# A change to a kernel

A Trainium2 kernel in Tile. Each change is traced through the code before it is run; then its result is given, and at the end why.

## The inputs

From the reference program:

~~~python
kernel_name = 'mk_adaln_ffn_d1_seqx_r4_50c2d7'
_drawn_inputs = setup_inputs
def setup_inputs(seed: int=0):
    np.random.seed(seed)
    _w = jnp.asarray
    def _rec_inputs():
        import jax
        import jax.numpy as jnp
        _rk = jax.random.key(seed)
        x = -1.394e-06 + 0.9999 * jax.random.normal(jax.random.fold_in(_rk, 1), (16, 256, 512), jnp.float32)
        _lenS = 256 - jax.random.randint(jax.random.fold_in(_rk, 7), (16,), 0, max(1, 256 // 4) + 1, jnp.int32)
        _lenS2 = 256 - jax.random.randint(jax.random.fold_in(_rk, 8), (16,), 0, max(1, 256 // 4) + 1, jnp.int32)
        cond_2048 = -0.00499425 + 1.0058 * jax.random.normal(jax.random.fold_in(_rk, 11), (16, 512), jnp.float32)
        return (x, cond_2048)
    x, cond_2048 = _rec_inputs()
    def _L0_cond_setup():
        import jax, jax.numpy as jnp
        import numpy as np
        B, T, D = (16, 128, 512)
        key = jax.random.key(seed)
        k0, k1, k2, k3 = jax.random.split(key, 4)
        scale = 1.0 / np.sqrt(D)
        return {'initial_state': jax.random.normal(k0, (B, D), jnp.float32), 'inputs': jax.random.normal(k1, (B, T, D), jnp.float32), 'W_ih': jax.random.normal(k2, (D, 3 * D), jnp.float32) * scale, 'W_hh': jax.random.normal(k3, (D, 3 * D), jnp.float32) * scale, 'b_ih': jnp.zeros((3 * D,), jnp.float32), 'b_hh': jnp.zeros((3 * D,), jnp.float32)}
    _L0_cond_all = _L0_cond_setup()
    _L0_cond_in = {k: v for k, v in _L0_cond_all.items() if k in ('W_ih', 'W_hh', 'b_ih', 'b_hh')}
    del _L0_cond_all
    def _L0_ffn_setup():
        import jax, jax.numpy as jnp
        import numpy as np
        NUM_EXPERTS = 16
        C = 1.0
        key = jax.random.key(seed)
        k1, k2, k3 = jax.random.split(key, 3)
        b, s, h = (4, 512, 512)
        return {'x': jax.random.normal(k1, (b, s, h), dtype=jnp.float32), 'router_w': jax.random.normal(k2, (h, NUM_EXPERTS), dtype=jnp.float32) * 0.02, 'router_b': jnp.zeros((NUM_EXPERTS,), dtype=jnp.float32), 'expert_w': jax.random.normal(k3, (h, h), dtype=jnp.float32) * 0.02, 'expert_b': jnp.zeros((h,), dtype=jnp.float32)}
    _L0_ffn_all = _L0_ffn_setup()
    _L0_ffn_in = {k: v for k, v in _L0_ffn_all.items() if k in ('router_w', 'router_b', 'expert_w', 'expert_b')}
    del _L0_ffn_all
    return {'x': x, 'cond_2048': cond_2048, 'L0_cond_W_ih': _L0_cond_in['W_ih'], 'L0_cond_W_hh': _L0_cond_in['W_hh'], 'L0_cond_b_ih': _L0_cond_in['b_ih'], 'L0_cond_b_hh': _L0_cond_in['b_hh'], 'L0_ffn_router_w': _L0_ffn_in['router_w'], 'L0_ffn_router_b': _L0_ffn_in['router_b'], 'L0_ffn_expert_w': _L0_ffn_in['expert_w'], 'L0_ffn_expert_b': _L0_ffn_in['expert_b']}
def setup_inputs(seed=0):
    import zlib
    import numpy as np
    out = dict(_drawn_inputs(seed))
    spreads = {'L0_cond_b_ih': (0.0, 0.8),
     'L0_cond_b_hh': (0.0, 0.8),
     'L0_ffn_router_b': (0.0, 0.8),
     'L0_ffn_expert_b': (0.0, 0.718)}
    factors = {'cond_2048': 8.0, 'L0_cond_W_hh': 4.561, 'L0_ffn_router_w': 3.627}
    for name, (base, spread) in spreads.items():
        noise = np.random.default_rng([zlib.crc32(name.encode()), seed]).standard_normal(out[name].shape)
        drawn = base * np.exp(spread * noise) if base else spread * noise
        out[name] = jnp.asarray(drawn.astype(out[name].dtype))
    for name, factor in factors.items():
        out[name] = (out[name] * factor).astype(out[name].dtype)
    return out
~~~

## The kernel

This version passes the check below.

~~~python
from contextlib import ExitStack
import concourse.bass as bass
import concourse.tile as tile
from concourse import mybir
from concourse.masks import make_identity
from concourse._compat import with_exitstack
F32 = mybir.dt.float32
BF16 = mybir.dt.bfloat16
F16 = mybir.dt.float16
I32 = mybir.dt.int32
AF = mybir.ActivationFunctionType
ALU = mybir.AluOpType
AX = mybir.AxisListType
@with_exitstack
def kernel_body(
    ctx: ExitStack,
    tc: tile.TileContext,
    x: bass.AP,
    cond: bass.AP,
    w_ih: bass.AP,
    w_hh: bass.AP,
    b_ih: bass.AP,
    b_hh: bass.AP,
    router_w: bass.AP,
    router_b: bass.AP,
    expert_w: bass.AP,
    expert_b: bass.AP,
    out: bass.AP,
):
    nc = tc.nc
    B, T, D = x.shape
    E = router_w.shape[1]
    P = 128
    QD = 32
    KC = D // P
    TG = P // B
    NG = T // TG
    TOPK = min(B * T // E, B * T)
    const = ctx.enter_context(tc.tile_pool(name="const", bufs=1))
    xs = const.tile([P, NG, D], F32, name="xs")
    ht = const.tile([P, NG, KC, P], F32, name="ht")
    HD = D // 2
    ewr = const.tile([P, KC, E + D], F32, name="ewr")
    lg = const.tile([P, E, NG], F32, name="lg")
    eb = const.tile([P, D], F32, name="eb")
    tot = const.tile([P, NG], F32, name="tot")
    QG = NG * E // P
    GH = P // E
    NQ = T // 4
    N_EARLY = 10
    ident = const.tile([P, P], F32, name="ident")
    same_f = const.tile([P, P], F32, name="same_f")
    same_h = const.tile([P, P], F16, name="same_h")
    row_of = const.tile([P, GH], F32, name="row_of")
    ones_b = const.tile([P, B], F32, name="ones_b")
    zero = xs[:, NG - 1, D - P // 2 :].bitcast(BF16)
    nc.gpsimd.memset(zero, 0.0)
    make_identity(nc, ident)
    def make_masks():
        nc.gpsimd.memset(ones_b, 1.0)
        shift = GH.bit_length() - 1
        at = xs[:, 10, 0:3].bitcast(I32)
        nc.gpsimd.iota(at[:, 0:1], pattern=[[0, 1]], base=0, channel_multiplier=1)
        nc.vector.tensor_single_scalar(at[:, 1:2], at[:, 0:1], shift, ALU.logical_shift_right)
        nc.vector.tensor_single_scalar(at[:, 2:3], at[:, 0:1], GH - 1, ALU.bitwise_and)
        at_f = xs[:, 11, 0:3]
        nc.vector.tensor_copy(at_f, at)
        to_i = xs[:, 11, P : 3 * P].bitcast(I32).rearrange("p (o e h) -> p o e h", o=2, h=GH)
        nc.gpsimd.iota(to_i[:, 0, :, :], pattern=[[1, E], [0, GH]], base=0, channel_multiplier=0)
        nc.gpsimd.iota(to_i[:, 1, :, :], pattern=[[0, E], [1, GH]], base=0, channel_multiplier=0)
        to = xs[:, 10, P : 3 * P].rearrange("p (o n) -> p o n", o=2)
        nc.vector.tensor_copy(to, to_i.rearrange("p o e h -> p o (e h)"))
        nc.vector.tensor_scalar(same_f, to[:, 0, :], at_f[:, 1:2], None, ALU.is_equal)
        nc.vector.tensor_copy(same_h, same_f)
        nc.vector.tensor_scalar(row_of, to[:, 1, 0:GH], at_f[:, 2:3], None, ALU.is_equal)
    def begin_sums(bank):
        n = bank.shape[-1]
        nc.tensor.matmul(
            bank, zero, zero[:, 0:E].unsqueeze(1).to_broadcast([P, n // E, E]), start=True, stop=True
        )
    early_groups = list(range(N_EARLY))
    late_groups = [g for g in range(NG) if g not in early_groups]
    AHEAD = 6
    RING = NG - 5
    def wide(g):
        return ht[:, g, :, :].rearrange("p k d -> p (k d)")
    ps_m = ctx.enter_context(tc.tile_pool(name="ps_m", bufs=2, space=bass.MemoryType.PSUM))
    def late_part(g, pe, k, cols):
        for j in range(KC):
            q = slice(QD * j, QD * (j + 1))
            nc.tensor.matmul(
                pe[q, cols],
                ht[:, g, k, q],
                ewr[:, k, E:][:, cols],
                start=False,
                stop=(k == KC - 1),
                tile_position=(0, QD * j),
                skip_group_check=True,
            )
    whole, halves_d = slice(0, D), [slice(0, HD), slice(HD, D)]
    quarters = [slice(P * i, P * (i + 1)) for i in range(KC)]
    late_items = [(g, whole) for g in late_groups[:-1]] + [(late_groups[-1], half) for half in halves_d]
    late = []
    late_sums = {}
    late_done = []
    gated = []
    def late_begin(pool):
        g, cols = late_items[len(late_done) + len(late)]
        pe = pool.tile([P, D], F32, name="pe", tag="pe")
        nc.scalar.copy(pe[:, cols], eb[:, cols])
        late.append(pe)
    def late_parts():
        for i, (g, cols) in enumerate(late_items):
            pe = late[0]
            for k in range(KC):
                for part in [cols] if gated or cols != whole else quarters:
                    late_part(g, pe, k, part)
                    if k == KC - 1 and part.stop == cols.stop:
                        if i + 2 < len(late_items):
                            late_begin(ps_m if (i + 2) % 6 < 2 else late_pool[0])
                        late.pop(0)
                        late_done.append((g, cols))
                        if gated:
                            late_sums[g, cols.start] = pe
                        else:
                            nc.scalar.copy(wide(g), pe)
                    yield
    late_pool = []
    parts = late_parts()
    def expert_for(n):
        for _ in range(n):
            next(parts, None)
    with (
        tc.tile_pool(name="wts", bufs=1) as wts,
        tc.tile_pool(name="xa", bufs=1) as xap,
        tc.tile_pool(name="xT", bufs=2) as xtp,
        tc.tile_pool(name="gates", bufs=1) as gp,
        tc.tile_pool(name="states", bufs=1) as sp,
        tc.tile_pool(name="ps_g", bufs=1, space=bass.MemoryType.PSUM) as ps_g,
    ):
        hs = sp.tile([P, KC, 2 * TG + 1, B], F32, name="hs")
        def slot(s):
            return 1 + (s - 1) % (2 * TG) if s else 0
        wih = wts.tile([P, KC, 3, D], F32, name="wih")
        whh = wts.tile([P, KC, 3, D], F32, name="whh")
        bias = wts.tile([P, 4, P], F32, name="bias")
        ring = xs[:, RING:, :].rearrange("p g d -> p (g d)")[:, 0 : AHEAD * 3 * P].rearrange(
            "p (s g d) -> p s g d", g=3, d=P
        )
        W2 = 3 * D // 2
        C2 = 3 * P // 2
        spare = xs[:, RING:, :].rearrange("p g d -> p (g d)")[:, AHEAD * 3 * P : AHEAD * 3 * P + C2]
        t_flat = xs[:, RING - 9 : RING, :].rearrange("p g d -> p (g d)").rearrange(
            "p (t k n) -> p t k n", t=3, n=W2
        )
        t1, t2, nt4 = (t_flat[:, i] for i in range(3))
        sums = xs[:, RING - 10, :].rearrange("p (i m n) -> p i m n", i=4, m=2)
        rb = wts.tile([P, E], F32, name="rb")
        b_raw = xs[0:2, 3:6, :]
        b_n = xs[0:1, 6, :]
        c0 = xs[0:B, 7, :]
        ones = wts.tile([2, QD], F32, name="ones")
        nc.vector.memset(ones, 1.0)
        r_bank, n_bank, z_bank, x_bank0, x_bank1, l_bank = banks = [
            ps_g.tile([P, D], F32, name=f"gates{i}") for i in range(6)
        ]
        rr, hn, zz = ([bank[:, P * i : P * (i + 1)] for i in range(2)] for bank in (r_bank, n_bank, z_bank))
        lgt = l_bank[:, 0:P]
        def quadrant(j, m=QD):
            return slice(QD * j, QD * j + m)
        def columns(ap, j):
            return ap.rearrange("p (c j i) -> p j c i", j=KC, i=QD)[:, j]
        xT = {}
        def load_xa(g, xa, j, qs):
            for o in range(2):
                q = QD * j + B * o
                qs[o].dma_start(
                    out=xa[q : q + B],
                    in_=x[:, g * TG + o : (g + 1) * TG : 2, j * P : (j + 1) * P],
                )
        def load_x(g, j, s):
            cols = slice(j * P, (j + 1) * P)
            nc.gpsimd.tensor_copy(xs[0:1, g, cols][:, 0:1], hs[0:1, 0, slot(s), 0:1])
            nc.sync.dma_start(out=xs[:, g, cols], in_=x[:, g * TG : (g + 1) * TG, cols])
        def new_xa():
            return xap.tile([P, TG // 2, P], F32, name="xa")
        def turn_x(g, xa, pairs=slice(0, TG // 2)):
            if g not in xT:
                xT[g] = xtp.tile([P, TG // 2, P], F32, name="xt")
            nc.vector.transpose(
                xT[g][:, pairs, :].rearrange("p q (c r) -> p q c r", c=KC),
                xa[:, pairs, :].rearrange("p q (i c) -> p q c i", c=KC),
            )
        queues = (nc.sync, nc.scalar)
        ET = mybir.EngineType
        dummy = gp.tile([1, 1], F32, name="dummy")
        with tc.manual_schedule(engines={ET.SP, ET.Activation, ET.Pool}):
            def load_gate(gate, queue):
                queue.dma_start(
                    out=whh[:, :, gate, :],
                    in_=w_hh[:, gate * D : (gate + 1) * D].rearrange("(c p) n -> p c n", c=KC),
                )
            def load_k(k, queue):
                queue.dma_start(
                    out=wih[:, k].rearrange("p g d -> p (g d)"),
                    in_=w_ih.rearrange("(p c) n -> p c n", c=KC)[:, k, :],
                )
            nc.gpsimd.dma_start(out=c0, in_=cond)
            nc.sync.dma_start(out=xs[:, 0, :], in_=x[:, 0:TG, :])
            load_k(0, nc.scalar)
            load_k(1, nc.sync)
            load_k(2, nc.scalar)
            load_k(3, nc.sync)
            load_gate(0, nc.scalar)
            load_gate(2, nc.sync)
            load_gate(1, nc.scalar)
            nc.sync.dma_start(out=xs[:, 1, :], in_=x[:, TG : 2 * TG, :])
            nc.scalar.activation(dummy, ones[0:1, 0:1], AF.Sigmoid)
            for dst, src in (
                (b_raw[0:1], b_ih.rearrange("(o g d) -> o g d", o=1, d=D)),
                (b_raw[1:2], b_hh.rearrange("(o g d) -> o g d", o=1, d=D)),
                (b_n, b_hh[2 * D :].rearrange("(o d) -> o d", o=1)),
            ):
                nc.gpsimd.dma_start(out=dst, in_=src)
            nc.sync.dma_start(out=ewr[:, :, E:], in_=expert_w.rearrange("(c p) n -> p c n", c=KC))
            nc.sync.dma_start(out=ewr[:, :, 0:E], in_=router_w.rearrange("(c p) n -> p c n", c=KC))
            nc.gpsimd.dma_start(out=rb, in_=router_b.rearrange("(o e) -> o e", o=1).to_broadcast([P, E]))
            nc.sync.dma_start(out=eb, in_=expert_b.rearrange("(o d) -> o d", o=1).to_broadcast([P, D]))
        def biases(bank):
            for i, rows in enumerate((b_raw[:, 0, :], b_raw[:, 1, :], b_raw[0:1, 2, :], b_n)):
                for j in range(KC):
                    nc.tensor.matmul(
                        bank[quadrant(j), P * i : P * (i + 1)],
                        ones[0 : rows.shape[0]],
                        columns(rows, j),
                        start=False,
                        stop=True,
                        tile_position=(0, QD * j),
                        skip_group_check=True,
                    )
        turned = gp.tile([P, P], F32, name="nT")
        def of_step(ap, odd):
            return ap.rearrange("p (c q b) -> p c q b", q=2, b=B)[:, :, odd, :]
        def gather(g, k):
            n = TG - 1 if g == NG - 1 else TG
            at = slot(g * TG + 1)
            nc.scalar.copy(
                ht[:, g, k, :].rearrange("p (b t) -> p b t", t=TG)[:, :, 0:n],
                hs[:, k, at : at + n, :].rearrange("p t b -> p b t"),
            )
        def logits(pl, ks, groups=range(KC), t=slice(0, TG)):
            by_t = lambda ap: ap.rearrange("p (b t) -> p b t", t=TG)[:, :, t]
            for k in ks:
                for g in groups:
                    q = quadrant(g % KC, E)
                    n = slice(0, P) if t == slice(0, TG) else None
                    nc.tensor.matmul(
                        pl[q, n] if n else by_t(pl[q]),
                        ewr[:, k, 0:E],
                        ht[:, g, k, n] if n else by_t(ht[:, g, k, :]),
                        start=False,
                        stop=(k == KC - 1),
                        tile_position=(0, QD * (g % KC)),
                        skip_group_check=True,
                    )
        def last_logits(pl):
            j = KC - 1
            for k in range(KC):
                nc.tensor.matmul(
                    pl[quadrant(j, E)].rearrange("p (b t) -> p b t", t=TG)[:, :, TG - 1],
                    ewr[:, k, 0:E],
                    hs[:, k, slot(T), :],
                    start=False,
                    stop=(k == KC - 1),
                    tile_position=(0, QD * j),
                    skip_group_check=True,
                )
                if k == KC // 2 - 1:
                    expert_for(1)
        def less_max(h, pl):
            l = gp.tile([P, KC, QD], F32, name="l")
            nc.vector.transpose(l.rearrange("p c e -> p (c e)"), pl)
            nc.vector.tensor_tensor(
                l[:, :, 0:E], l[:, :, 0:E], rb.unsqueeze(1).to_broadcast([P, KC, E]), ALU.add
            )
            mx = gp.tile([P, KC], F32, name="mx")
            nc.vector.tensor_reduce(mx, l[:, :, 0:E], AX.X, ALU.max)
            nc.vector.tensor_tensor(
                lg[:, :, KC * h : KC * (h + 1)],
                l[:, :, 0:E].rearrange("p c e -> p e c"),
                mx.unsqueeze(1).to_broadcast([P, E, KC]),
                ALU.subtract,
            )
        def softmax(gs, stage):
            w = lg[:, :, gs]
            if stage == 0:
                nc.scalar.activation(w, w, AF.Exp)
            elif stage == 1:
                nc.vector.tensor_reduce(tot[:, gs], w.rearrange("p e g -> p g e"), AX.X, ALU.add)
            elif stage == 2:
                nc.vector.reciprocal(tot[:, gs], tot[:, gs])
            else:
                n = gs.stop - gs.start
                nc.vector.tensor_tensor(w, w, tot[:, gs].unsqueeze(1).to_broadcast([P, E, n]), ALU.mult)
        pes = {}
        def expert_begin(g):
            pes[g] = ps_m.tile([P, D], F32, name="pe", tag="pe")
            nc.scalar.copy(pes[g], eb)
        def expert(g, k, cols):
            for j in range(KC):
                nc.tensor.matmul(
                    pes[g][quadrant(j), cols],
                    ht[:, g, k, quadrant(j)],
                    ewr[:, k, E:][:, cols],
                    start=False,
                    stop=(k == KC - 1),
                    tile_position=(0, QD * j),
                    skip_group_check=True,
                )
        def expert_done(g, half):
            d = slice(HD * half, HD * (half + 1))
            nc.vector.tensor_copy(wide(g)[:, d], pes[g][:, d])
        def preset_first(p):
            nc.scalar.copy(rr[p % 2], ring[:, p % AHEAD, 0, :])
        def preset_rest(p):
            nc.scalar.copy(hn[p % 2], bias[:, 3, :])
            if p % (KC * TG // 2) == TG + 1:
                nc.scalar.copy(
                    lgt.rearrange("p (c e) -> p c e", e=QD),
                    zero.rearrange("p (c e) -> p c e", c=KC),
                )
            nc.scalar.copy(zz[p % 2], ring[:, p % AHEAD, 1, :])
        def x_part(p, k, bank, gates=slice(0, 3), start=True):
            g, pair = divmod(p, TG // 2)
            lhs = xT[g][:, pair, QD * k : QD * (k + 1)]
            at = slice(P * gates.start, P * gates.stop)
            for j in range(KC):
                nc.tensor.matmul(
                    bank[quadrant(j), at],
                    lhs,
                    columns(wih[:, k, gates, :].rearrange("p g d -> p (g d)"), j),
                    start=start and k == 0,
                    stop=(k == KC - 1),
                    tile_position=(0, QD * j),
                    skip_group_check=True,
                )
        def x_done(p, bank):
            nc.vector.tensor_tensor(
                ring[:, p % AHEAD, :, :], bank[:, 0 : 3 * P].rearrange("p (g d) -> p g d", d=P), bias[:, 0:3, :], ALU.add
            )
        low, high = slice(0, W2), slice(W2, 2 * W2)
        flat = lambda k: wih[:, k].rearrange("p g d -> p (g d)")
        bias_f = bias.rearrange("p i d -> p (i d)")
        c_sum, b_sum = (x_bank0[:, C2 * i : C2 * (i + 1)] for i in range(2))
        a_sum, d_sum = (x_bank1[:, C2 * i : C2 * (i + 1)] for i in range(2))
        e_sum = l_bank[:, P : P + C2]
        def mixes(part):
            b11, b12 = (wih[:, 0:2].rearrange("p k g d -> p k (g d)")[:, :, cols] for cols in (low, high))
            b21, b22 = (wih[:, 2:4].rearrange("p k g d -> p k (g d)")[:, :, cols] for cols in (low, high))
            dst, one, other = ((t1, b12, b11), (t2, b22, t1), (nt4, b21, t2), (b12, b22, b12))[part]
            nc.gpsimd.tensor_tensor(dst, one, other, ALU.subtract)
        def x_sums(g):
            of = xT[g].rearrange("p (m o) d -> p m o d", o=2)
            a11, a12, a21, a22 = (of[:, :, o, P // 2 * h : P // 2 * (h + 1)] for o in range(2) for h in range(2))
            s1, s2, s3, s4 = (sums[:, i] for i in range(4))
            nc.vector.tensor_tensor(s1, a21, a22, ALU.add)
            nc.vector.tensor_tensor(s2, s1, a11, ALU.subtract)
            nc.vector.tensor_tensor(s3, a11, a21, ALU.subtract)
            nc.vector.tensor_tensor(s4, a12, s2, ALU.subtract)
        def x_of(quad, o, h):
            g, m = divmod(quad, 2)
            return xT[g][:, 2 * m + o, P // 2 * h : P // 2 * (h + 1)]
        def x_product(i, quad):
            s_of = lambda n: sums[:, n - 1, quad % 2]
            at = lambda h, cols: [flat(2 * h + k)[:, cols] for k in range(2)]
            of = lambda t: [t[:, k] for k in range(2)]
            dst, lhs, rows = {
                1: lambda: (a_sum, x_of(quad, 0, 0), at(0, low)),
                2: lambda: (a_sum, x_of(quad, 0, 1), at(1, low)),
                3: lambda: (c_sum, s_of(4), at(1, high)),
                4: lambda: (d_sum, x_of(quad, 1, 1), of(nt4)),
                5: lambda: (e_sum, s_of(1), of(t1)),
                6: lambda: (b_sum, s_of(2), of(t2)),
                7: lambda: (b_sum, s_of(3), at(0, high)),
            }[i]()
            for k in range(2):
                for j in range(KC):
                    nc.tensor.matmul(
                        dst[quadrant(j)],
                        lhs[:, QD * k : QD * (k + 1)],
                        columns(rows[k], j),
                        start=False,
                        stop=(k == 1),
                        tile_position=(0, QD * j),
                        skip_group_check=True,
                    )
        def ring_of(quad, o, at=0):
            return ring[:, (2 * quad + o) % AHEAD].rearrange("p g d -> p (g d)")[:, at : at + C2]
        def x_rest(quad):
            one, two = (ring_of(quad, o, C2) for o in range(2))
            nc.vector.tensor_tensor(two, b_sum, one, ALU.add)
            nc.vector.tensor_tensor(one, c_sum, one, ALU.add)
        def h_part(s, gate, ks):
            p, odd = divmod(s, 2)
            m = QD if odd else B
            dst, gate_ = {"r": (rr[p % 2], 0), "z": (zz[p % 2], 1), "n": (hn[p % 2], 2)}[gate]
            for k in ks:
                lhs = hs[:, k, slot(s) - odd : slot(s) + 1, :].rearrange("p t b -> p (t b)")
                for j in range(KC):
                    nc.tensor.matmul(
                        dst[quadrant(j, m)],
                        lhs,
                        columns(whh[:, k, gate_, :], j),
                        start=False,
                        stop=(k == KC - 1),
                        tile_position=(0, QD * j),
                        skip_group_check=True,
                    )
        idles = [ps_m.tile([P, D], F32, name="idle", tag="pe") for _ in range(2)]
        def keep_clock(n, banks=idles):
            for i in range(n):
                begin_sums(banks[i % len(banks)])
        with tc.manual_schedule(engines={ET.PE, ET.Activation, ET.DVE, ET.Pool}):
            make_masks()
            for bank in banks:
                begin_sums(bank)
            keep_clock(8)
            held = (r_bank, n_bank, z_bank, x_bank0, x_bank1)
            def spread_x(g, bank):
                xT[g] = xtp.tile([P, TG // 2, P], F32, name="xt")
                for c in range(KC):
                    nc.tensor.transpose(bank[:, P * c : P * (c + 1)], xs[:, g, c::KC], ident)
                for q in range(TG // 2):
                    to = xT[g][:, q, :].rearrange("p (c o b) -> p c o b", c=KC, b=B)
                    nc.vector.tensor_copy(
                        to, bank.rearrange("p (c b t) -> p c t b", c=KC, t=TG)[:, :, 2 * q : 2 * q + 2, :]
                    )
            spread_x(0, idles[0])
            keep_clock(2, (idles[1],))
            for k in range(KC):
                for p in range(KC):
                    x_part(p, k, held[p], start=False)
                if k == 1:
                    mixes(0)
                elif k == 3:
                    for part in range(1, 4):
                        mixes(part)
                if k == 1:
                    for c in range(KC):
                        nc.tensor.transpose(
                            idles[1][:, B * c : B * (c + 1)], c0[:, P * c : P * (c + 1)], ident[0:B, 0:B]
                        )
                    nc.vector.tensor_copy(
                        hs[:, :, 0, :], idles[1][:, 0 : KC * B].rearrange("p (k b) -> p k b", b=B)
                    )
                elif k == 2:
                    biases(l_bank)
                    nc.vector.tensor_copy(bias, l_bank.rearrange("p (g d) -> p g d", d=P))
            spread_x(1, idles[0])
            nc.scalar.copy(a_sum, bias_f[:, 0:C2])
            nc.vector.tensor_tensor(spare, bias_f[:, C2 : 2 * C2], bias_f[:, 0:C2], ALU.subtract)
            for p in range(KC):
                x_done(p, held[p])
                if p == 0:
                    preset_first(0)
                elif p == 2:
                    preset_rest(0)
            x_sums(1)
            keep_clock(2)
        first, second = range(KC // 2), range(KC // 2, KC)
        with tc.manual_schedule(engines={ET.PE, ET.Activation, ET.DVE, ET.Pool, ET.SP}):
            seen = gp.tile([1, 8], F32, name="seen")
            units = [
                (g, k, cols)
                for g in early_groups
                for cols in (slice(0, 3 * P), slice(3 * P, D))
                for k in range(KC)
            ]
            due = 0
            done = []
            copied = 0
            for s in range(T):
                p, odd = divmod(s, 2)
                g, c = divmod(s, TG)
                for ks in (first, second):
                    h_part(s, "r", ks)
                    h_part(s, "n", ks)
                h_part(s, "z", range(KC))
                q4, quad = s % 4, s // 4 + 2
                r = gp.tile([P, P], F32, name=f"r{odd}")
                nc.scalar.activation(r, rr[p % 2], AF.Sigmoid)
                if not odd and p < T // 2 - 1:
                    preset_first(p + 1)
                nc.vector.tensor_copy(seen[0:1, s % 8 : s % 8 + 1], r[0:1, 0:1])
                late_four = q4 == 0 and 2 < quad <= NQ
                if late_four:
                    x_product(4, quad - 1)
                if quad < NQ:
                    for i in ((1,), (2, 5), (6,), (7, 3))[q4]:
                        x_product(i, quad)
                apart = g > KC and g % KC == 1 and c in (2, 6)
                if apart:
                    logits(lgt, (c // 2 - 1, c // 2) if c == 2 else (2, 3), range(g - 5, g - 1))
                elif s > 2 * TG:
                    if quad < NQ:
                        due += 3 if q4 == 2 else 0
                    else:
                        due += 3 if late_four else 6
                while units and units[0][0] in pes:
                    g_, k, cols = units[0]
                    n = (cols.stop - cols.start) // P
                    if n > due:
                        break
                    due -= n
                    units.pop(0)
                    expert(g_, k, cols)
                    if (k, cols.stop) == (KC - 1, D):
                        done += [(g_, 0), (g_, 1)]
                if s == T - 2:
                    logits(lgt, range(KC), range(NG - KC, NG - 1))
                if s == T - 1:
                    logits(lgt, range(KC), range(NG - 1, NG), slice(0, TG - 1))
                if s >= T - 2:
                    expert_for(4)
                halves = [
                    (half, slice(QD * ks[0], QD * (ks[-1] + 1)), slice(ks[0], ks[-1] + 1))
                    for half, ks in enumerate((first, second))
                ]
                t, nT, zT = (
                    [gp.tile([P, P // 2], F32, name=f"{name}{half}") for half in range(2)]
                    for name in (f"t{odd}", "nT", "zT")
                )
                u, v = (
                    [gp.tile([P, KC // 2, B], F32, name=f"{name}{half}") for half in range(2)]
                    for name in ("u", "v")
                )
                zs = [gp.tile([P, P // 2], F32, name=f"zs{odd}{half}") for half in range(2)]
                for half, cols, ks in halves:
                    nc.vector.tensor_tensor(t[half], r[:, cols], hn[p % 2][:, cols], ALU.mult)
                for half, cols, ks in halves:
                    nc.vector.tensor_tensor(t[half], t[half], ring[:, p % AHEAD, 2, cols], ALU.add)
                for half, cols, ks in halves:
                    nc.scalar.activation(t[half], t[half], AF.Tanh)
                    nc.scalar.activation(zs[half], zz[p % 2][:, cols], AF.Sigmoid)
                if not odd and p < T // 2 - 1:
                    preset_rest(p + 1)
                if late_four:
                    nc.scalar.copy(ring_of(quad - 1, 1), d_sum)
                if quad < NQ:
                    if q4 == 0:
                        nc.scalar.copy(b_sum, a_sum)
                        nc.scalar.copy(e_sum, spare)
                    elif q4 == 1:
                        nc.scalar.copy(ring_of(quad, 0), a_sum)
                        nc.scalar.copy(a_sum, bias_f[:, 0:C2])
                    elif q4 == 2:
                        nc.scalar.copy(c_sum, b_sum)
                        nc.scalar.copy(ring_of(quad, 0, C2), e_sum)
                    else:
                        nc.scalar.copy(d_sum, b_sum)
                if g == NG - 1:
                    if c < KC:
                        gather(g - 1, c)
                elif g and c % 2:
                    gather(g - 1, c // 2)
                if (
                    len(pes) < N_EARLY
                    and len(pes) - copied <= (1 if units and units[0][0] in pes else 0)
                    and (q4 == 2 or quad >= NQ)
                    and s >= TG
                    and (not pes or units[0][0] not in pes or units[0][2].start)
                ):
                    expert_begin(len(pes))
                def turn_n(half):
                    nc.vector.transpose(nT[half], t[half])
                def turn_z(half):
                    nc.vector.transpose(zT[half], zs[half])
                def less_n(half):
                    nc.vector.tensor_tensor(
                        u[half], hs[:, halves[half][2], slot(s), :], of_step(nT[half], odd), ALU.subtract
                    )
                def by_z(half):
                    nc.vector.tensor_tensor(v[half], u[half], of_step(zT[half], odd), ALU.mult)
                def plus_n(half):
                    nc.vector.tensor_tensor(
                        hs[:, halves[half][2], slot(s + 1), :], v[half], of_step(nT[half], odd), ALU.add
                    )
                for f, half in (
                    (turn_n, 0), (turn_z, 0), (less_n, 0), (turn_n, 1), (by_z, 0),
                    (turn_z, 1), (plus_n, 0), (less_n, 1), (by_z, 1), (plus_n, 1),
                ):
                    f(half)
                if q4 == 3 and quad < NQ:
                    x_rest(quad)
                if apart and c == 6:
                    less_max(g // KC - 1, lgt)
                if done and s > 6 * TG and (c in (1, 2, 4) or quad >= NQ):
                    g_, half = done.pop(0)
                    expert_done(g_, half)
                    copied += half
                if c == 0 and 0 < g < NG - 1:
                    x_sums(g + 1)
                elif c in (5, 6) and g + 2 < NG:
                    turn_x(g + 2, xa_next, slice(2 * (c - 5), 2 * (c - 4)))
                if c >= KC:
                    if 1 < g < RING - 10:
                        load_x(g, c - KC, s)
                elif g + 2 < NG:
                    if c == 0:
                        xa_next = new_xa()
                    nc.gpsimd.tensor_copy(xa_next[quadrant(c), 0, 0:1], hs[quadrant(c), 0, slot(s), 0:1])
                    load_xa(g + 2, xa_next, c, (nc.sync, nc.sync))
                if s > T - TG:
                    for g_ in range(RING - 10 + 2 * (c - 1), min(RING, RING - 10 + 2 * c)):
                        nc.gpsimd.tensor_copy(xs[0:1, g_, 0:1], hs[0:1, 0, slot(s), 0:1])
                        nc.sync.dma_start(out=xs[:, g_, :], in_=x[:, g_ * TG : (g_ + 1) * TG, :])
                if s == T - 2:
                    for k in range(KC):
                        gather(NG - 1, k)
                if s in (T - 4, T - 2):
                    late_begin(ps_m)
            assert not units and not done
            last_logits(lgt)
            nc.vector.tensor_copy(
                ht[:, NG - 1, :, :].rearrange("p k (b t) -> p k b t", t=TG)[:, :, :, TG - 1], hs[:, :, slot(T), :]
            )
            for g in range(RING, NG):
                nc.sync.dma_start(out=xs[:, g, :], in_=x[:, g * TG : (g + 1) * TG, :])
            expert_for(6)
            old, new = slice(0, NG - KC), slice(NG - KC, NG)
            softmax(old, 0)
            less_max(NG // KC - 1, lgt)
            softmax(old, 1)
            softmax(new, 0)
            softmax(old, 2)
            softmax(new, 1)
            softmax(new, 2)
            softmax(old, 3)
            softmax(new, 3)
    with (
        tc.tile_pool(name="route", bufs=1) as rt,
        tc.tile_pool(name="work", bufs=2) as wk,
        tc.tile_pool(name="ps_s", bufs=1, space=bass.MemoryType.PSUM) as ps_s,
        tc.tile_pool(name="ps_n", bufs=1, space=bass.MemoryType.PSUM) as ps_n,
        tc.tile_pool(name="ps_e", bufs=4, space=bass.MemoryType.PSUM) as ps_e,
    ):
        late_pool.append(ps_e)
        sT = rt.tile([P, QG * P], F32, name="sT")
        ge = rt.tile([P, QG * P], BF16, name="ge")
        at_least = rt.tile([P, QG * P], F32, name="at_least")
        by_row = lambda ap: ap.rearrange("p (q b t) -> p b q t", q=QG, b=B)
        by_step = lambda ap: ap.rearrange("p b (q t) -> p b q t", q=QG)
        def count(at, name):
            cnt = wk.tile([P, 1], F16, name=name)
            with nc.allow_low_precision("whole numbers up to a row's length, exact in float16"):
                nc.vector.tensor_scalar(
                    ge, sT, at.bitcast(F32), None, ALU.is_ge, ALU.add, accum_out=cnt
                )
            return cnt
        def by_bits(known, high, low, counts, meanwhile):
            below = (1 << low) - 1
            cand = wk.tile([P, 1], I32, name="cand")
            nc.vector.memset(cand, known | 1 << high)
            for bit in range(high, low - 1, -1):
                cnt = count(cand, "cnt")
                n = counts[:, bit - low : bit - low + 1]
                nc.tensor.matmul(n, same_h, cnt, start=True, stop=True)
                meanwhile(bit)
                off = wk.tile([P, 1], I32, name="off")
                nc.vector.tensor_scalar(off, n, float(TOPK), float(1 << bit), ALU.is_lt, ALU.mult)
                nxt = wk.tile([P, 1], I32, name="cand")
                if bit == low and not below:
                    nc.vector.tensor_tensor(nxt, cand, off, ALU.bitwise_xor)
                else:
                    nc.vector.scalar_tensor_tensor(
                        nxt, cand, 1 << (bit - 1) if bit > low else below, off,
                        ALU.bitwise_or, ALU.bitwise_xor,
                    )
                cand = nxt
            return cand
        def above(counts):
            n = counts.shape[-1]
            too_few = rt.tile([P, n], F32, name="too_few")
            nc.vector.tensor_copy(too_few, counts)
            nc.vector.scalar_tensor_tensor(too_few, too_few, float(TOPK), too_few, ALU.is_lt, ALU.mult)
            room = rt.tile([P, 1], F32, name="room")
            nc.vector.tensor_reduce(room, too_few, AX.X, ALU.max)
            nc.vector.tensor_scalar(room, room, -1.0, float(TOPK), ALU.mult, ALU.add)
            return room
        def sum_weights(q, pg):
            nc.tensor.matmul(pg[:, q, :], at_least[:, q * P : (q + 1) * P], row_of, start=True, stop=True)
        def gate_of(pg):
            gate = rt.tile([P, NG], F32, name="gate")
            nc.vector.tensor_copy(
                gate.rearrange("p (h q) -> p h q", q=QG), pg.rearrange("p q h -> p h q")
            )
            return gate
        def store(g, sums, gate, cols=whole):
            nc.vector.scalar_tensor_tensor(
                xs[:, g, cols], sums[:, cols], gate[:, g : g + 1], xs[:, g, cols], ALU.mult, ALU.add
            )
            nc.sync.dma_start(out=out[:, g * TG : (g + 1) * TG, cols], in_=xs[:, g, cols])
        HIGH, LOW, KNOWN = 27, 13, 3 << 28
        NTOP = 8
        flag = rt.tile([1, 1], I32, name="flag")
        order = rt.tile([P, NTOP], F32, name="order")
        for i in range(NTOP):
            nc.gpsimd.memset(order[:, i : i + 1], float(i + 1))
        with tc.manual_schedule(engines={ET.PE, ET.Activation, ET.DVE}):
            bank = ps_s.tile([P, D], F32, name="bank", tag="s")
            ps = bank[:, 0 : (KC - 1) * P].rearrange("p (c d) -> p c d", d=P)
            by_counts = lambda n: bank[:, (KC - 1) * P : (KC - 1) * P + n]
            pg = bank[:, 0 : QG * GH].rearrange("p (q h) -> p q h", h=GH)
            ps_last = ps_n.tile([P, P], F32, name="ps_last", tag="n")
            lg_f = lg.rearrange("p e g -> p (e g)")
            for c in range(KC - 1):
                nc.tensor.transpose(ps[:, c, :], lg_f[:, c :: KC], ident)
            nc.tensor.transpose(ps_last, lg_f[:, KC - 1 :: KC], ident)
            by_block = sT.rearrange("p (q c i) -> p c q i", q=QG, c=KC)
            nc.scalar.copy(by_block[:, 0 : KC - 1], ps[:, 0 : KC - 1, :].rearrange("p c (q i) -> p c q i", q=QG))
            nc.vector.tensor_copy(by_block[:, KC - 1], ps_last.rearrange("p (q i) -> p q i", q=QG))
            expert_for(5)
            counts = by_counts(HIGH - LOW + 1)
            top = by_bits(KNOWN, HIGH, LOW, counts, lambda bit: expert_for(6))
            nc.vector.scalar_tensor_tensor(at_least, sT, top.bitcast(F32), sT, ALU.is_le, ALU.mult)
            most = rt.tile([P, NTOP], F32, name="most")
            nc.vector.max(out=most, in_=at_least)
            spread = rt.tile([P, GH, NTOP], F32, name="spread")
            nc.vector.tensor_tensor(
                spread,
                row_of.unsqueeze(2).to_broadcast([P, GH, NTOP]),
                most.unsqueeze(1).to_broadcast([P, GH, NTOP]),
                ALU.mult,
            )
            expert_for(4)
            all_most = ps_n.tile([P, GH * NTOP], F32, name="all_most", tag="n")
            nc.tensor.matmul(all_most, same_f, spread.rearrange("p h n -> p (h n)"), start=True, stop=True)
            expert_for(6)
            room = above(counts)
            nc.vector.max(out=most, in_=all_most)
            kth = rt.tile([P, 1], F32, name="kth")
            nc.vector.scalar_tensor_tensor(
                order, order, room, most, ALU.is_equal, ALU.mult, accum_out=kth
            )
            for q in range(QG):
                part = slice(q * P, (q + 1) * P)
                nc.vector.scalar_tensor_tensor(at_least[:, part], sT[:, part], kth, sT[:, part], ALU.is_ge, ALU.mult)
                sum_weights(q, pg)
                if q % 2:
                    expert_for(2)
            gate = gate_of(pg)
            gated.append(True)
            items = [(g, whole) for g in early_groups] + late_items
            for i, (g, cols) in enumerate(items):
                while g in late_groups and (g, cols) not in late_done:
                    expert_for(1)
                step = i - (len(items) - 6)
                if step == 1:
                    n = ps_n.tile([P, 1], F32, name="n", tag="n")
                    nc.tensor.matmul(n, same_h, cnt, start=True, stop=True)
                elif step == 2:
                    n_wrong = ps_n.tile([1, 1], F32, name="n_wrong", tag="n")
                    nc.tensor.matmul(n_wrong, wrong, wrong, start=True, stop=True)
                store(g, late_sums.get((g, cols.start), wide(g)), gate, cols)
                if step == 0:
                    cnt = count(kth, "cnt")
                elif step == 1:
                    wrong = wk.tile([P, 1], F16, name="wrong")
                    nc.vector.tensor_scalar(wrong, n, float(TOPK), None, ALU.not_equal)
                elif step == 2:
                    nc.vector.tensor_copy(flag, n_wrong)
        again = nc.values_load(flag, min_val=0, max_val=P)
        with tc.If(again > 0):
            before_f = rt.tile([P, P], F32, name="before_f")
            of_row = rt.tile([P, 1], F32, name="of_row")
            steps = rt.tile([P, GH], F32, name="steps")
            for h in range(GH):
                nc.gpsimd.memset(steps[:, h : h + 1], float(h))
            nc.vector.tensor_tensor(steps, steps, row_of, ALU.mult)
            nc.vector.tensor_reduce(of_row, steps, AX.X, ALU.add)
            for h in range(GH):
                nc.gpsimd.memset(before_f.rearrange("p (e h) -> p e h", h=GH)[:, :, h], float(h))
            nc.vector.tensor_scalar(before_f, before_f, of_row, None, ALU.is_gt)
            nc.vector.tensor_tensor(before_f, before_f, same_f, ALU.mult)
            keep = rt.tile([P, B, QG * TG], F32, name="keep")
            nc.gpsimd.memset(keep, 1.0)
            nc.gpsimd.memset(keep[:, :, 0:1], 0.0)
            for g in range(NG):
                nc.sync.dma_start(out=xs[:, g, :], in_=x[:, g * TG : (g + 1) * TG, :])
            counts = by_counts(30)
            kth = by_bits(0, 29, 0, counts, lambda bit: None).bitcast(F32)
            eq = rt.tile([P, B, QG * TG], F32, name="eq")
            nc.vector.tensor_scalar(by_step(eq), by_row(sT), kth, None, ALU.is_equal)
            rank = rt.tile([P, B, QG * TG], F32, name="rank")
            nc.vector.tensor_tensor_scan(
                rank.rearrange("p b t -> p (b t)"),
                keep.rearrange("p b t -> p (b t)"),
                eq.rearrange("p b t -> p (b t)"),
                0.0,
                ALU.mult,
                ALU.add,
            )
            row = rt.tile([P, B], F32, name="row")
            nc.vector.tensor_scalar(row, rank[:, :, QG * TG - 1], -1.0, None, ALU.mult)
            upto = rt.tile([P, B], F32, name="upto")
            nc.vector.tensor_tensor_scan(upto, ones_b, row, 0.0, ALU.mult, ALU.add)
            nc.vector.tensor_tensor(upto, upto, row, ALU.subtract)
            n_first = ps_n.tile([P, B], F32, name="n_first", tag="n")
            nc.tensor.matmul(n_first, before_f, row, start=True, stop=False)
            nc.tensor.matmul(n_first, same_f, upto, start=False, stop=True)
            nc.vector.scalar_tensor_tensor(at_least, sT, kth, sT, ALU.is_ge, ALU.mult)
            nc.vector.tensor_tensor(rank, rank, eq, ALU.mult)
            last = rt.tile([P, B], F32, name="last")
            nc.vector.tensor_scalar(last, n_first, above(counts), 0.0, ALU.add, ALU.max)
            nc.vector.tensor_tensor(
                rank, rank, last.unsqueeze(2).to_broadcast([P, B, QG * TG]), ALU.is_le
            )
            for q in range(QG):
                nc.vector.tensor_tensor(
                    by_row(at_least)[:, :, q, :], by_step(rank)[:, :, q, :], by_row(at_least)[:, :, q, :], ALU.mult
                )
                sum_weights(q, pg)
            gate = gate_of(pg)
            for g in range(NG):
                sums = wide(g)
                if (g, 0) in late_sums:
                    sums = ps_e.tile([P, D], F32, name="pe", tag="pe")
                    nc.scalar.copy(sums, eb)
                    for k in range(KC):
                        late_part(g, sums, k, whole)
                store(g, sums, gate)
_INS = [
    "x", "cond_2048", "L0_cond_W_ih", "L0_cond_W_hh", "L0_cond_b_ih", "L0_cond_b_hh",
    "L0_ffn_router_w", "L0_ffn_router_b", "L0_ffn_expert_w", "L0_ffn_expert_b",
]
_OUTS = [((16, 256, 512), "float32")]
def kernel(**inputs):
    import numpy as _np
    import concourse.bacc as _bacc
    import concourse.tile as _tile
    from concourse import mybir as _mybir
    from concourse.bass_utils import run_bass_kernel_spmd as _run
    nc = _bacc.Bacc("TRN2", target_bir_lowering=False, num_devices=1)
    arrays, args = {}, []
    for name in _INS:
        a = _np.ascontiguousarray(inputs[name])
        arrays[f"in_{name}_dram"] = a
        args.append(nc.dram_tensor(f"in_{name}_dram", a.shape, _mybir.dt.from_np(a.dtype), kind="ExternalInput").ap())
    for i, (shape, dtype) in enumerate(_OUTS):
        dt = _mybir.dt.from_np(_np.dtype(dtype))
        args.append(nc.dram_tensor(f"out_{i}_dram", shape, dt, kind="ExternalOutput").ap())
    with _tile.TileContext(nc) as tc:
        kernel_body(tc, *args)
    r = _run(nc, [arrays], core_ids=[0])
    got = tuple(r.results[0][f"out_{i}_dram"] for i in range(len(_OUTS)))
    return got[0]
~~~

## The check

Each version is built for the chip and then run in the instruction-level simulator with its race detector on. The run must end, and the outputs must be finite and agree with the reference within bounds. A version can fail by a data race, a semaphore race, a deadlock, NaN or inf, wrong values, a read of memory that it has not written, or a refusal by the build. The simulator fills memory that was never written with NaN and refuses most reads of bytes that still belong to an earlier tile. Tile gives a tile its slot at its first write; tiles of one tag take their slots in the order in which the code first writes them, while other ready work may be reordered; a deadlock over slots is found when the kernel is built.

## Change 1, to the kernel above

~~~diff
--- before.py
+++ after.py
@@ -117,7 +117,7 @@
                     late_part(g, pe, k, part)
                     if k == KC - 1 and part.stop == cols.stop:
                         if i + 2 < len(late_items):
-                            late_begin(ps_m if (i + 2) % 6 < 2 else late_pool[0])
+                            late_begin(ps_m if i < 1 or (i + 5) % 6 > 3 else late_pool[0])
                         late.pop(0)
                         late_done.append((g, cols))
                         if gated:
@@ -207,14 +207,14 @@
                 )
             nc.gpsimd.dma_start(out=c0, in_=cond)
             nc.sync.dma_start(out=xs[:, 0, :], in_=x[:, 0:TG, :])
-            load_k(0, nc.scalar)
-            load_k(1, nc.sync)
-            load_k(2, nc.scalar)
-            load_k(3, nc.sync)
-            load_gate(0, nc.scalar)
-            load_gate(2, nc.sync)
-            load_gate(1, nc.scalar)
-            nc.sync.dma_start(out=xs[:, 1, :], in_=x[:, TG : 2 * TG, :])
+            nc.scalar.dma_start(out=xs[:, 1, :], in_=x[:, TG : 2 * TG, :])
+            load_k(0, nc.sync)
+            load_k(1, nc.scalar)
+            load_k(2, nc.sync)
+            load_k(3, nc.scalar)
+            load_gate(0, nc.sync)
+            load_gate(2, nc.scalar)
+            load_gate(1, nc.sync)
             nc.scalar.activation(dummy, ones[0:1, 0:1], AF.Sigmoid)
             for dst, src in (
                 (b_raw[0:1], b_ih.rearrange("(o g d) -> o g d", o=1, d=D)),
@@ -222,10 +222,16 @@
                 (b_n, b_hh[2 * D :].rearrange("(o d) -> o d", o=1)),
             ):
                 nc.gpsimd.dma_start(out=dst, in_=src)
-            nc.sync.dma_start(out=ewr[:, :, E:], in_=expert_w.rearrange("(c p) n -> p c n", c=KC))
-            nc.sync.dma_start(out=ewr[:, :, 0:E], in_=router_w.rearrange("(c p) n -> p c n", c=KC))
             nc.gpsimd.dma_start(out=rb, in_=router_b.rearrange("(o e) -> o e", o=1).to_broadcast([P, E]))
-            nc.sync.dma_start(out=eb, in_=expert_b.rearrange("(o d) -> o d", o=1).to_broadcast([P, D]))
+        def load_expert(part, s):
+            first = eb[0:1, 0:1] if part == KC else ewr[0:1, part, 0:1]
+            nc.gpsimd.tensor_copy(first, hs[0:1, 0, slot(s), 0:1])
+            if part == KC:
+                nc.sync.dma_start(out=eb, in_=expert_b.rearrange("(o d) -> o d", o=1).to_broadcast([P, D]))
+            else:
+                rows = slice(P * part, P * (part + 1))
+                nc.sync.dma_start(out=ewr[:, part, 0:E], in_=router_w[rows, :])
+                nc.sync.dma_start(out=ewr[:, part, E:], in_=expert_w[rows, :])
         def biases(bank):
             for i, rows in enumerate((b_raw[:, 0, :], b_raw[:, 1, :], b_raw[0:1, 2, :], b_n)):
                 for j in range(KC):
@@ -436,6 +442,7 @@
                         to, bank.rearrange("p (c b t) -> p c t b", c=KC, t=TG)[:, :, 2 * q : 2 * q + 2, :]
                     )
             spread_x(0, idles[0])
+            spread_x(1, idles[1])
             keep_clock(2, (idles[1],))
             for k in range(KC):
                 for p in range(KC):
@@ -456,16 +463,15 @@
                 elif k == 2:
                     biases(l_bank)
                     nc.vector.tensor_copy(bias, l_bank.rearrange("p (g d) -> p g d", d=P))
-            spread_x(1, idles[0])
-            nc.scalar.copy(a_sum, bias_f[:, 0:C2])
-            nc.vector.tensor_tensor(spare, bias_f[:, C2 : 2 * C2], bias_f[:, 0:C2], ALU.subtract)
+                    nc.scalar.copy(a_sum, bias_f[:, 0:C2])
+                    nc.vector.tensor_tensor(spare, bias_f[:, C2 : 2 * C2], bias_f[:, 0:C2], ALU.subtract)
+                    x_sums(1)
             for p in range(KC):
                 x_done(p, held[p])
                 if p == 0:
                     preset_first(0)
                 elif p == 2:
                     preset_rest(0)
-            x_sums(1)
             keep_clock(2)
         first, second = range(KC // 2), range(KC // 2, KC)
         with tc.manual_schedule(engines={ET.PE, ET.Activation, ET.DVE, ET.Pool, ET.SP}):
@@ -491,7 +497,7 @@
                 nc.scalar.activation(r, rr[p % 2], AF.Sigmoid)
                 if not odd and p < T // 2 - 1:
                     preset_first(p + 1)
-                nc.vector.tensor_copy(seen[0:1, s % 8 : s % 8 + 1], r[0:1, 0:1])
+                nc.vector.tensor_copy(seen[0:1, s % 8 : s % 8 + 1], hn[p % 2][0:1, 0:1])
                 late_four = q4 == 0 and 2 < quad <= NQ
                 if late_four:
                     x_product(4, quad - 1)
@@ -541,6 +547,7 @@
                     nc.vector.tensor_tensor(t[half], t[half], ring[:, p % AHEAD, 2, cols], ALU.add)
                 for half, cols, ks in halves:
                     nc.scalar.activation(t[half], t[half], AF.Tanh)
+                for half, cols, ks in halves:
                     nc.scalar.activation(zs[half], zz[p % 2][:, cols], AF.Sigmoid)
                 if not odd and p < T // 2 - 1:
                     preset_rest(p + 1)
@@ -586,8 +593,8 @@
                         hs[:, halves[half][2], slot(s + 1), :], v[half], of_step(nT[half], odd), ALU.add
                     )
                 for f, half in (
-                    (turn_n, 0), (turn_z, 0), (less_n, 0), (turn_n, 1), (by_z, 0),
-                    (turn_z, 1), (plus_n, 0), (less_n, 1), (by_z, 1), (plus_n, 1),
+                    (turn_n, 0), (turn_n, 1), (less_n, 0), (turn_z, 0), (less_n, 1),
+                    (by_z, 0), (turn_z, 1), (plus_n, 0), (by_z, 1), (plus_n, 1),
                 ):
                     f(half)
                 if q4 == 3 and quad < NQ:
@@ -614,6 +621,8 @@
                     for g_ in range(RING - 10 + 2 * (c - 1), min(RING, RING - 10 + 2 * c)):
                         nc.gpsimd.tensor_copy(xs[0:1, g_, 0:1], hs[0:1, 0, slot(s), 0:1])
                         nc.sync.dma_start(out=xs[:, g_, :], in_=x[:, g_ * TG : (g_ + 1) * TG, :])
+                if 0 < s < KC + 2:
+                    load_expert(s - 1, s)
                 if s == T - 2:
                     for k in range(KC):
                         gather(NG - 1, k)
@@ -626,7 +635,7 @@
             )
             for g in range(RING, NG):
                 nc.sync.dma_start(out=xs[:, g, :], in_=x[:, g * TG : (g + 1) * TG, :])
-            expert_for(6)
+            expert_for(12)
             old, new = slice(0, NG - KC), slice(NG - KC, NG)
             softmax(old, 0)
             less_max(NG // KC - 1, lgt)
@@ -719,7 +728,7 @@
             by_block = sT.rearrange("p (q c i) -> p c q i", q=QG, c=KC)
             nc.scalar.copy(by_block[:, 0 : KC - 1], ps[:, 0 : KC - 1, :].rearrange("p c (q i) -> p c q i", q=QG))
             nc.vector.tensor_copy(by_block[:, KC - 1], ps_last.rearrange("p (q i) -> p q i", q=QG))
-            expert_for(5)
+            expert_for(2)
             counts = by_counts(HIGH - LOW + 1)
             top = by_bits(KNOWN, HIGH, LOW, counts, lambda bit: expert_for(6))
             nc.vector.scalar_tensor_tensor(at_least, sT, top.bitcast(F32), sT, ALU.is_le, ALU.mult)
~~~

### Trace

1. The hunks, in order.
   - `late_parts`: pool choice for item `i + 2`; tag `"pe"` of `ps_m` (bufs=2) against `ps_e` (bufs=4).
   - Loads: `xs[:, 1, :]` moves to the front of the scalar queue; `load_k` and `load_gate` swap queues.
   - `ewr` and `eb` are no longer loaded up front. `load_expert(part, s)` does it, with a Pool touch of one element and then sync DMAs.
   - `spread_x(1, ...)` moves up and uses `idles[1]`.
   - The `a_sum` copy, `spare` and `x_sums(1)` move into `k == 2`.
   - `seen` reads `hn` instead of `r`.
   - The Tanh and Sigmoid activations are split into two loops.
   - The order of the turn, less, by and plus operations changes.
   - `load_expert(s - 1, s)` is called for `0 < s < KC + 2`.
   - `expert_for(6)` becomes `expert_for(12)`; in the route block `expert_for(5)` becomes `expert_for(2)`.

2. Pool choice. Sizes: B=16, T=256, TG=8, NG=32, KC=4, so `early_groups` is 0..9 and `late_groups` is 10..31. The old test `(i + 2) % 6 < 2` is true at i=4, 5, 10, 11, so items 6, 7, 12, 13 went to `ps_m`. The new test `i < 1 or (i + 5) % 6 > 3` is true at i=0, 5, 6, 11, 12, so items 2, 7, 8, 13, 14 go to `ps_m` and items 3..6, 9..12 go to `ps_e`. Item 2 is now in `ps_m` along with items 0 and 1, which `if s in (T - 4, T - 2): late_begin(ps_m)` puts there. That makes three tiles on a tag of two slots. Does item 2 find a free slot?

3. When i=0 ends. Item 0 is `(10, whole)` and `gated` is empty, so each k has four quarters, 16 yields in all. Calls: `expert_for(4)` at s=254 gives 4 and at s=255 gives 8. `last_logits` calls `expert_for(1)` at k=1, giving 9. The old `expert_for(6)` reached 15, one short of the end. The new `expert_for(12)` reaches 21. The 16th `next` therefore falls inside the block `tc.manual_schedule(engines={ET.PE, ET.Activation, ET.DVE, ET.Pool, ET.SP})`, before `late_pool.append(ps_e)`. The new test is true at i=0, which avoids indexing the empty list, so there is no Python error. The index is `late_items[0 + 2]`, item 2, which is the right one.

4. The lines run by that 16th `next`, in order:
   - the last quarter matmuls into item 0's `pe`;
   - `late_begin(ps_m)`: `pe = pool.tile(...)`, then `nc.scalar.copy(pe[:, cols], eb[:, cols])`, the first write of item 2, on Activation;
   - `late.pop(0)` and the append to `late_done`;
   - `nc.scalar.copy(wide(g), pe)`, the last read of item 0, also on Activation.

   At the first write of item 2, one `ps_m` slot is item 0's and the other is item 1's. Item 1 was seeded at s=254, and its matmuls are all still to be issued (calls 17 onward). Item 0's slot is freed only after all its accessors, the later `nc.scalar.copy(wide(g), pe)` among them.

5. Could Activation do the read of item 0 first? Activation is in the manual set, so its order is the written one: item 2's seed, then item 0's evacuation. The seed waits for item 0's slot, and the evacuation stands behind the seed. Could item 1's slot serve instead? Its release needs item 1's matmuls and its own scalar copy at the end of i=1, which is also after the seed on Activation. Neither slot can come free, so this is a cycle.

6. Could another member of the tag change that? The idle tiles and the ten `pes` tiles come before item 0 in first-write order, and their last uses are earlier. They cannot free a third slot, since bufs is 2. In the old code item 6 was begun at i=4, after the evacuations of items 0 and 1 had been written, so its wait was behind no dependent. The same holds for the new items 7 and 8: at i=5 and i=6, items 1 and 2 are long evacuated. Only item 2 is wrong.

7. Front loads. `xs[:, 1, :]` is read by `spread_x(1, idles[1])` and written by a single DMA whose completion Tile tracks. `wih` and `whh` keep the same slices and sources. Closed by the unchanged `out=` expressions.

8. `load_expert`. Calls at s=1..5 give parts 0..4, and part 4 = KC loads `eb`. Rows `128*part .. +128` into `ewr[:, part]` match the old `"(c p) n -> p c n"` with c=KC. The first read of `eb` is `expert_begin` at s >= 8, and the first `ewr` reads come still later. The one-element touches are overwritten by the DMA after them, and `hs[0:1, 0, slot(s), 0:1]` was written at step s-1. Closed.

9. `spread_x(1, idles[1])`. The four transposes cover columns 0..511 of the bank and DVE copies them out; `keep_clock(2, (idles[1],))` then zeroes the bank. The conditioning transposes at k=1 overwrite their own columns. `xtp` has bufs=2, which holds `xT[0]` and `xT[1]` together. Closed.

10. Work moved to k=2. `a_sum` lies in `x_bank1`, which is `held[4]`. The loop `for p in range(KC)` uses `held[0..3]`, so nothing there is overwritten. `bias` is copied just before its uses. `spare` sits at float offsets 2304..2495 from group 27, while `zero` begins at 4*512+448=2496, so they do not meet. `x_sums(1)` reads `xT[1]`, filled in step 9, and writes `xs[:, 17]`, outside the mixes' groups 18..26. Closed.

11. Step loop. `hn[p % 2][0:1, 0:1]` is preset and accumulated before `seen` reads it. In the new order turn_n(0) and turn_n(1) precede less_n(0) and less_n(1), turn_z precedes by_z for each half, and by_z precedes plus_n. Every operand is produced first. Splitting the activations changes only order. Closed.

12. Route count. Calls stand at 21 on leaving the first block and reach 23 after `expert_for(2)`. `late_pool[0]` exists by i=1 (call 32), so item 3 gets `ps_e`. Nothing further fails there.

13. Weighing. Steps 7 to 12 close. Steps 4 and 5 give a cycle that holds on every schedule: item 2's seed on Activation needs a `ps_m` slot whose release needs a later Activation instruction. It should be met while Tile assigns slots, before any simulation. The forecast is a deadlock over the slots of tag `"pe"` in `ps_m`.

Verdict before the run: it deadlocks (chance of passing: 3 in 100).

### Result

The version deadlocked.

~~~text
DeadlockException: Deadlock detected!
Tile pe_26993 (needed by I-26994, InstTensorCopy from kernel.py::110) is waiting for a slot of tag 'pe' (without tag= or offset=, a tile's tag is its name) of pool 'ps_m' (bufs=2); all of that tag's slots are held by pe_26642, pe_26848.
If the tiles on a line above must be live at the same time, raise bufs= for their tag or give some of them another tag.
  line 861, in kernel: with _tile.TileContext(nc) as tc:
~~~

## Trying a fix

Steps 3 to 5 found this fault. pe_26993 is item 2; the held pe_26642 and pe_26848 are items 0 and 1 of ps_m (bufs=2), and I-26994 is item 2's seed. It needs item 0's evacuation written before it, since both are in Activation's fixed order.

~~~diff
--- before.py
+++ after.py
@@ -117,12 +117,12 @@
                     late_part(g, pe, k, part)
                     if k == KC - 1 and part.stop == cols.stop:
+                        if gated:
+                            late_sums[g, cols.start] = pe
+                        else:
+                            nc.scalar.copy(wide(g), pe)
                         if i + 2 < len(late_items):
                             late_begin(ps_m if i < 1 or (i + 5) % 6 > 3 else late_pool[0])
                         late.pop(0)
                         late_done.append((g, cols))
-                        if gated:
-                            late_sums[g, cols.start] = pe
-                        else:
-                            nc.scalar.copy(wide(g), pe)
                     yield
     late_pool = []
~~~

Item 0's copy now precedes item 2's seed, so its slot can come free. Items 7 and 8 reuse the slots of evacuated items 1 and 2. The gate comes after call 127, with items 0 to 6 evacuated; from then on each reused slot belongs to an item already stored, and ps_e never needs a fifth. The index of late_begin is unchanged. The remaining risk is a fault in the reordered loads or steps that the deadlock hid. Chance of passing: 86 in 100.

The patched version passed the check.

The run confirms that the patched order builds and passes the check in the simulator; it was not run on a chip. The patch cures the fault for the check and keeps every line of the change. It gives up only the head start of an ungated item's next seed over the copy to `wide(g)`. No run tested the reordered loads or steps alone.

## Why change 1 failed

A tile's first write must not stand ahead of the last use that frees its slot when `manual_schedule` fixes both on one engine. The rule follows from the stated slot rules and that fixed order. The kernel before the change had the same two lines in the same order, but only 15 calls fell in the first block, and item 2 came from `ps_e`, where a slot was free.

On a chip. The build stops while the instructions are being ordered, so no program exists and nothing reaches a chip.

The trace in hindsight. Steps 4 and 5 decided it and hold. Recounted against the code: 16 yields for item 0, 9 calls before the changed `expert_for`, 21 after it, and item 1 ending at call 32. Step 2 stops its lists short: with 23 late items, the old test is also true at i=16 and 17 (items 18 and 19), and the new one at i=17 and 18 (items 19 and 20). The omission does not touch the verdict. The parts of the change that steps 7 to 12 close are kept in the patched version, and its pass shows no fault in them, though no run tested them singly.

To carry over. When a change moves a rotating tile into a pool whose slots are all live, check whether, on an engine in `manual_schedule`, the new tile's first write is issued before a use that each of those slots still needs to come free. Count generator calls by hand to see where that point falls.
